# A change to a kernel

A Trainium2 kernel in raw Bass. Each change is traced through the code before it is run; then its result is given, and at the end why.

## The inputs

From the reference program:

~~~python
kernel_name = 'mk_decoder_postln_d2_seqx_r8_89e35b'
~~~

The reference program's inputs, by name, type and shape:

~~~text
x: float32 [32, 128, 128]
ctx_1024: float32 [32, 128, 128]
mask_BxS2_ff1: float32 [32, 128]
L0_attn_Wq: float32 [128, 128]
L0_attn_Wk: float32 [8, 128]
L0_attn_Wv: float32 [8, 128]
L0_xattn_Wq: float32 [128, 128]
L0_xattn_Wk: float32 [128, 128]
L0_xattn_Wv: float32 [128, 128]
L0_xattn_Wo: float32 [128, 128]
L0_ffn_wqkv: float32 [2, 128, 1536]
L0_ffn_q_scale: float32 [2, 64]
L0_ffn_k_scale: float32 [2, 64]
L0_ffn_wo: float32 [2, 512, 128]
L0_ffn_ln_g: float32 [2, 128]
L0_ffn_ln_b: float32 [2, 128]
L0_ffn_w1: float32 [2, 128, 682]
L0_ffn_b1: float32 [2, 682]
L0_ffn_w2: float32 [2, 341, 128]
L0_ffn_b2: float32 [2, 128]
L1_attn_W_kv_down: float32 [128, 128]
L1_attn_W_k_up: float32 [128, 128]
L1_attn_W_v_up: float32 [128, 128]
L1_attn_W_q: float32 [128, 128]
L1_attn_W_q_rope: float32 [128, 32]
L1_attn_W_k_rope: float32 [128, 32]
L1_attn_W_o: float32 [128, 128]
L1_xattn_wq: float32 [128, 128]
L1_xattn_wk: float32 [128, 128]
L1_xattn_wv: float32 [128, 128]
L1_xattn_ln_gamma: float32 [128]
L1_xattn_ln_beta: float32 [128]
L1_xattn_dense_w: float32 [128, 128]
L1_xattn_dense_b: float32 [128]
L1_ffn_in_proj_w: float32 [4, 384, 128]
L1_ffn_in_proj_b: float32 [4, 384]
L1_ffn_out_proj_w: float32 [4, 128, 128]
L1_ffn_out_proj_b: float32 [4, 128]
L1_ffn_ln1_w: float32 [4, 128]
L1_ffn_ln1_b: float32 [4, 128]
L1_ffn_lin1_w: float32 [4, 512, 128]
L1_ffn_lin1_b: float32 [4, 512]
L1_ffn_lin2_w: float32 [4, 128, 512]
L1_ffn_lin2_b: float32 [4, 128]
L1_ffn_ln2_w: float32 [4, 128]
L1_ffn_ln2_b: float32 [4, 128]
L1_ffn_gate_w: float32 [4, 128]
L1_ffn_gate_b: float32 [4]
~~~

## The kernel

This version passes the check below. Parts that the changes do not touch are left out, as marked.

~~~python
import numpy as np
import concourse.bass as bass
from concourse import mybir
F32 = mybir.dt.float32
F32R = mybir.dt.float32r
U32 = mybir.dt.uint32
BF16 = mybir.dt.bfloat16
ACT = mybir.ActivationFunctionType
ALU = mybir.AluOpType
AXX = mybir.AxisListType.X
B, S, D = 32, 128, 128
G = 4
NG = B // G
H, HD = 16, 8
HU = 4
NU = H // HU
LH, LD, WINDOW = 8, 64, 64
# ... lines 18 to 21 left out
E, DFF = 4, 512
# ... lines 23 to 29 left out
def bcast(ap, dim, n):
    a = ap.unsqueeze(dim)
    shape = list(a.shape)
    shape[dim] = n
    return a.broadcast_to(shape)
# ... lines 35 to 37 left out
        self.sem = nc.alloc_semaphore(name)
# ... lines 39 to 51 left out
        self.stats2 = self.new(nc, "stats2")
# ... lines 53 to 57 left out
        self.norm2 = self.new(nc, "norm2")
# ... lines 59 to 61 left out
        self.fin_added = self.new(nc, "fin_added")
        self.em_ready = self.new(nc, "em_ready")
        self.zm_ready = self.new(nc, "zm_ready")
        self.scaled = self.new(nc, "scaled")
        self.based = self.new(nc, "based")
# ... lines 67 to 77 left out
        self.res_added = self.new(nc, "res_added")
        self.fin_norm = self.new(nc, "fin_norm")
        self.fin_scaled = self.new(nc, "fin_scaled")
# ... lines 81 to 121 left out
        self.xn_ready = self.new(nc, "xn_ready")
        self.x_turned = self.new(nc, "x_turned")
        self.xt_ready = self.new(nc, "xt_ready")
        self.xt_kept = self.new(nc, "xt_kept")
        self.x_kept = self.new(nc, "x_kept")
        self.q_done = self.new(nc, "q_done")
# ... lines 128 to 132 left out
        self.stats = self.new(nc, "stats")
        self.means = self.new(nc, "means")
        self.spread = self.new(nc, "spread")
        self.vars = self.new(nc, "vars")
        self.rstd = self.new(nc, "rstd")
        self.nmean = self.new(nc, "nmean")
        self.summed = self.new(nc, "summed")
# ... lines 140 to 150 left out
        self.second = Memory()
        self.second.stats, self.second.means, self.second.spread = self.stats2, self.means2, self.spread2
        self.second.vars, self.second.rstd, self.second.nmean = self.vars2, self.rstd2, self.nmean2
# ... lines 154 to 159 left out
def pipeline(eng, n, depth, step):
    head = (depth - 1) + (depth - 1) % 2
    for k in range(head):
        step(k, k % 2, [0 <= k - d < n for d in range(depth)])
    with eng.Fori(head // 2, n // 2) as i:
        for p in range(2):
            step(i * 2 + p, p, [True] * depth)
    for k in range(n, n + depth - 1):
        step(k, k % 2, [0 <= k - d < n for d in range(depth)])
def rounds(eng, n, depth, unroll, step):
    head = depth - 1 + (n - depth + 1) % unroll
    off = head % unroll
    for k in range(head):
        step(k // unroll, k % unroll, [0 <= k - d < n for d in range(depth)])
    with eng.Fori(head // unroll, (n - off) // unroll) as i:
        for p in range(unroll):
            step(i, p + off, [True] * depth)
    for k in range(n, n + depth - 1):
        step(k // unroll, k % unroll, [0 <= k - d < n for d in range(depth)])
def written_out(n, depth, unroll, step):
    for k in range(n + depth - 1):
        step(k // unroll, k % unroll, [0 <= k - d < n for d in range(depth)])
class Item:
    def __init__(self, i, q, lag):
        turn, self.at = divmod(q - lag, RING)
        self.round = i + turn
        self.b = self.round * RING + self.at
# ... lines 187 to 190 left out
def dyn(start, size):
    return slice(start, start + size) if isinstance(start, int) else bass.ds(start, size)
# ... lines 193 to 198 left out
CONSTS = [("ident", D), ("kmask", HU), ("kmask_wide", HU), ("qmask", NU), ("qmask_wide", 2), ("shift", S),
          ("ones", D), ("blocks_sel", D + H), ("qcos", LD), ("qsin", LD), ("kcos", LD), ("ksin", LD),
          ("ropecos", S), ("ropesin", S), ("minus_half", 16), ("place", 4 * H), ("block", HD), ("lower", E * E),
# ... lines 202 to 221 left out
        def _(dve):
            dve.memset(ones, -1.0)
            dve.memset(m.Kd.bitcast(F32), 0.0).then_inc(s.preset.sem, 1)
            dve.memset(m.QB[:, 0].bitcast(F32), 0.0)
        @block.gpsimd
        def _(pool):
            pool.memset(m.Qd.bitcast(F32), 0.0)
            pool.memset(m.QB[:, 1].bitcast(F32), 0.0)
        @block.sync
        def _(sp):
            sp.wait_ge(*s.preset(1))
            sp.dma_start(m.Kd[15:128:16].bitcast(F32), ones).then_inc(s.preset.sem, 16)
            sp.wait_ge(*s.preset(17))
# ... lines 235 to 237 left out
def attention(nc, m, s, *, causal, scale, w_out, target):
    LAG_S, LAG_M, LAG_T, LAG_MIX, LAG_O, LAG_W, LAG_X = 3, 4, 5, 6, 7, 8, 9
    DEPTH_A = LAG_X + 1
    NC = B // 2
# ... lines 242 to 246 left out
    with nc.Block() as block:
# ... lines 248 to 256 left out
            def step(i, q, on):
                if on[LAG_M]:
                    t = Item(i, q, LAG_M)
                    sp.wait_ge(*s.m_ready(t.b + 1))
                    sp.dma_start(m.QB[15:32:16, t.par].rearrange("p r j s -> p (r j s)").bitcast(F32),
                                 m.MS[:, t.par, :]).then_inc(s.m_stacked[t.par].sem, 16)
                if on[1] and q % 2 == 1:
                    load(Item(i, q, 1))
# ... lines 265 to 415 left out
        def _(dve):
# ... lines 417 to 426 left out
            def step(i, q, on):
# ... lines 428 to 434 left out
                if on[LAG_X]:
# ... lines 436 to 443 left out
                    dst = x if target == "x" else m.QT[:, dyn(t.b * S, S)]
# ... lines 445 to 473 left out
def wide_attention(nc, m, s, *, causal, scale, wide, w_out, target):
    with nc.Block() as block:
        @block.vector
        def _(dve):
            dve.memset(m.VSW[:, :, :, HD + 1:32], 0.0)
            dve.memset(m.VSW[:, :, :, HD:HD + 1], 1.0)
    kmask = m.c("kmask_wide") if wide else m.c("kmask")
    with nc.Block() as block:
# ... lines 482 to 507 left out
            def step(k, p, on):
                if on[0]:
                    stage(k, p)
                if on[1] and not wide:
                    pool.wait_ge(*s.mixed((k - 2) * NU))
                    pool.tensor_copy(m.VSW[:, 1 - p, :, 0:HD],
                                     m.V[:, dyn(k - 1, 1), :, :].rearrange("p a h d -> p (a h) d")
                                     ).then_inc(s.v_staged.sem, 1)
# ... lines 516 to 599 left out
        def _(dve):
# ... lines 601 to 625 left out
            def divide(b, p):
# ... lines 627 to 629 left out
                dve.tensor_tensor(m.ON[:, p, :].rearrange("p (h d) -> p h d", h=H), o[:, :, 0:HD],
                                  bcast(m.rs[:, :], 2, HD), ALU.mult).then_inc(s.divided.sem, 1)
            def add(b, p):
                x = m.X[:, dyn(b, 1), :].rearrange("p a d -> p (a d)")
                if w_out is not None:
                    dve.wait_ge(*s.projected(b + 1))
                    src = m.ps[7][:, 0:D]
                else:
                    dve.wait_ge(*s.divided(b + 1))
                    src = m.ON[:, p, :]
                dst = x if target == "x" else m.QT[:, dyn(b * S, S)]
                dve.tensor_tensor(dst, src, x, ALU.add).then_inc(s.added.sem, 1)
# ... lines 642 to 658 left out
                    divide(k - 4, p)
                if on[2]:
                    shift(k - 2, 2)
                    shift(k - 2, 3)
            pipeline(dve, B, 6, step)
    s.close(hi_ready=B, lo_ready=B, staged=B, v_staged=B, scored=NU * B, maxed=NU * B, shifted=NU * B, exped=NU * B, turned=NU * B,
# ... lines 665 to 671 stand in the diff
    dve.wait_ge(*s.stats(g + 1))
    st = m.st[:, p, 0:n, :]
    dve.tensor_tensor(m.df[:, p, 0:n], st[:, :, 1], st[:, :, 4], ALU.subtract)
    dve.tensor_tensor(m.sm[:, p, 0:n], st[:, :, 1], st[:, :, 4], ALU.add)
# ... lines 676 to 681 stand in the diff
    dve.scalar_tensor_tensor(m.ve[:, p, 0:n], m.cv[:, p, 0:n], 1.0 / D, m.dd[:, p, 0:n], ALU.mult,
                             ALU.add).then_inc(s.vars.sem, 1)
def ln_apply(dve, m, s, g, p, n, src, dst):
    dve.wait_ge(*s.rstd(g + 1))
    dve.scalar_tensor_tensor(m.nm[:, p, 0:n], m.sm[:, p, 0:n], -0.5, m.rv[:, p, 0:n], ALU.mult,
                             ALU.mult).then_inc(s.nmean.sem, 1)
# ... lines 688 to 693 stand in the diff
    pool.tensor_tensor(m.rv[:, p, 0:n], m.ve[:, p, 0:n], m.c("minus_half")[:, 0:n], ALU.pow).then_inc(s.rstd.sem, 1)
def project(nc, m, s, *, ln, source, ctx, wq, wk, wv, bq=None, bk=None, bv=None, keep=False):
    v_at = 3 if ln else 1
    with nc.Block() as block:
        if ctx is not None:
            @block.sync
            def _(sp):
                def step(g, p, on):
                    sp.wait_ge(*s.v_done(g - 1))
                    sp.dma_start(m.CT[:, p, :], ctx[:, dyn(g * G * S, G * S)]).then_inc(s.ct_loaded[p].sem, 16)
                pipeline(sp, NG, 1, step)
        @block.gpsimd
        def _(pool):
            def step(k, p, on):
                if on[0]:
                    if source == "xt":
                        pool.wait_ge(*s.v_done(k - 1))
                        pool.tensor_copy(m.XT[:, p, :], m.XTA[:, dyn(k * G * S, G * S)]).then_inc(s.xt_ready.sem, 1)
                    elif ln:
                        rstd_on(pool, m, s, k, p, G)
                    else:
                        pool.wait_ge(*s.x_turned(k - 1))
                        pool.tensor_copy(m.XN[:, p], m.X[:, dyn(k * G, G), :]).then_inc(s.xn_ready.sem, 1)
                if on[1]:
                    g, q = k - 1, 1 - p
                    x = m.X[:, dyn(g * G, G), :]
                    if ln:
                        pool.wait_ge(*s.xn_ready(g + 1))
                        pool.tensor_copy(x, m.XN[:, q]).then_inc(s.x_kept.sem, 1)
                    if keep:
                        pool.wait_ge(*s.xt_ready(g + 1))
                        pool.tensor_copy(m.XTA[:, dyn(g * G * S, G * S)], m.XT[:, q, :]).then_inc(s.xt_kept.sem, 1)
            pipeline(pool, NG, 2, step)
        @block.tensor
        def _(pe):
            def turn(g, p):
                pe.wait_ge(*s.xn_ready(g + 1))
                pe.wait_ge(*s.xt_ready(g - 1))
                for j in range(G):
                    last = pe.transpose(m.ps[p][:, j * S:(j + 1) * S], m.XN[:, p, j, :], m.c("ident"))
                last.then_inc(s.x_turned.sem, 1)
            def keys_values(g, p, src):
                pe.wait_ge(*s.k_ready(g - 1))
                pe.matmul(m.ps[4 + p][:, :], wk, src[:, p, :], start=True, stop=True).then_inc(s.k_done.sem, 1)
# ... lines 738 to 742 left out
            def step(k, p, on):
                if source == "x" and on[0]:
                    turn(k, p)
                if on[1]:
                    g, q = k - 1, 1 - p
                    if ctx is not None:
                        pe.wait_ge(s.ct_loaded[q].sem, (k - 1 - q) * 8 + 16 + s.ct_loaded[q].base)
                        keys_values(g, q, m.CT)
                    pe.wait_ge(*s.xt_ready(g + 1))
                    pe.wait_ge(*s.q_ready(g - 1))
                    pe.matmul(m.ps[2 + q][:, :], wq, m.XT[:, q, :], start=True, stop=True).then_inc(s.q_done.sem, 1)
                    if ctx is None:
                        keys_values(g, q, m.XT)
            pipeline(pe, NG, 2, step)
        @block.scalar
        def _(act):
            def step(k, p, on):
# ... lines 760 to 766 left out
                if on[1]:
# ... lines 768 to 772 left out
                    else:
                        act.activation(m.QT[:, cols], m.ps[2 + q][:, :], ACT.Identity,
                                       bias=bq).then_inc(s.q_ready.sem, 1)
# ... lines 776 to 778 left out
                    else:
                        act.activation(m.KT[:, cols], m.ps[4 + q][:, :], ACT.Identity,
                                       bias=bk).then_inc(s.k_ready.sem, 1)
# ... lines 782 to 809 left out
    s.close(q_done=NG, k_done=NG, v_done=NG, q_ready=NG, k_ready=NG, v_ready=NG, xt_ready=NG)
    if source == "x":
        s.close(xn_ready=NG, x_turned=NG)
    if ln:
        s.close(stats=NG, means=NG, spread=NG, vars=NG, rstd=NG, nmean=NG, x_kept=NG)
# ... lines 815 to 819 left out
def local_attention(nc, m, s, d):
# ... lines 821 to 826 left out
        def _(dve):
            for i, (co, si, sc, factor) in enumerate((("qcos", "qsin", "qs", 8.0), ("kcos", "ksin", "ks", 1.0))):
                sc = m.w(f"f{d}_{sc}")
                dve.scalar_tensor_tensor(fields.straight[:, i, :], m.c(co), factor, sc, ALU.mult, ALU.mult)
                dve.scalar_tensor_tensor(fields.swapped[:, i, 0:half], m.c(si)[:, 0:half], factor, sc[:, half:LD],
                                         ALU.mult, ALU.mult)
                dve.scalar_tensor_tensor(fields.swapped[:, i, half:LD], m.c(si)[:, half:LD], factor, sc[:, 0:half],
                                         ALU.mult, ALU.mult)
        @block.gpsimd
        def _(pool):
            pool.memset(fields.HT[:, :, 0:1], 0.0)
            pool.memset(fields.least[:, :], 1e-24)
            pool.memset(fields.V[:, :, :, LD:LD + 1], 1.0)
    with nc.Block() as block:
# ... lines 841 to 860 left out
                                       m.c("minus_half")[:, 0:2 * LH], ALU.pow).then_inc(s.powered.sem, 1)
# ... lines 862 to 1021 left out
        def _(dve):
            def rotate(i, a, squared, used, rotated):
                dve.wait_ge(*squared(a + 1))
                dve.wait_ge(*used(a))
                src = m.ps[i][:, :].rearrange("p (h d) -> p h d", h=LH)
# ... lines 1027 to 1084 left out
def gated_mlp(nc, m, s, d):
# ... lines 1086 to 1088 left out
    NC = len(HCH)
    with nc.Block() as block:
        @block.gpsimd
        def _(pool):
            def step(g, p, on):
                pool.wait_ge(*s.xn_ready(g - 1))
                pool.tensor_copy(f.XS[:, p], m.X[:, dyn(g * G, G), :]).then_inc(s.xs_ready.sem, 1)
                rstd_on(pool, m, s, g, p, G)
            pipeline(pool, NG, 1, step)
# ... lines 1098 to 1131 left out
        def _(act):
            def step(k, p, on):
                if on[1]:
                    for c, (at, n) in enumerate(HCH):
                        u = (k - 1) * NC + c
                        act.wait_ge(*s.g_done(u + 1))
                        act.wait_ge(*s.gated(u - NC + 1))
                        act.activation(f.GT[0:n, c, :], m.ps[1 + c][0:n, :], ACT.Gelu,
                                       bias=b1[0:n, NC + c:NC + c + 1]).then_inc(s.gelued.sem, 1)
                if on[0]:
                    act.wait_ge(*s.x_turned(k + 1))
                    act.wait_ge(*s.a_done((k - 1) * NC))
                    act.activation(f.HT[:, p, :], m.ps[0][:, :], ACT.Identity, bias=lb,
                                   scale=lg).then_inc(s.xt_ready.sem, 1)
            pipeline(act, NG, 2, step)
        @block.vector
        def _(dve):
            def step(k, p, on):
                if on[0]:
# ... lines 1151 to 1154 left out
                    dve.wait_ge(*s.x_turned(k - 1))
# ... lines 1156 to 1158 left out
                for c, (at, n) in enumerate(HCH):
                    if on[0] and c == 1:
                        ln_apply(dve, m, s, k, p, G, lambda j: f.XS[:, p, j, :],
                                 lambda j: f.XN[:, p, j, :]).then_inc(s.xn_ready.sem, 1)
                    if on[2] and c == 1:
# ... lines 1164 to 1166 left out
                        x = m.X[:, dyn(g * G, G), :]
                        dve.tensor_tensor(x, m.ps[7][:, :].rearrange("p (j d) -> p j d", j=G), x,
                                          ALU.add).then_inc(s.added.sem, 1)
                    if on[1]:
# ... lines 1171 to 1173 left out
                        dve.wait_ge(*s.a_done(u + 1))
                        dve.wait_ge(*s.projected(k - 2))
                        dve.scalar_tensor_tensor(f.HH[0:n, q, c, :], m.ps[4 + c][0:n, :], b1[0:n, c:c + 1],
                                                 f.GT[0:n, c, :], ALU.add, ALU.mult).then_inc(s.gated.sem, 1)
            pipeline(dve, NG, 3, step)
    s.close(xs_ready=NG, biased=NG, stats=NG, means=NG, spread=NG, vars=NG, rstd=NG, nmean=NG, x_shifted=NG,
# ... lines 1180 to 1217 stand in the diff
                def step(g, p, on):
                    sp.wait_ge(*s.xn_ready(g + 1))
                    sp.dma_start(out[dyn(g * G, G), :, :].rearrange("b s d -> s b d"),
                                 m.X[:, dyn(g * G, G), :]).then_inc(s.stored.sem, 16)
                pipeline(sp, NG, 1, step)
                sp.wait_ge(*s.stored(16 * NG))
    s.close(stats=NG, means=NG, spread=NG, vars=NG, rstd=NG, nmean=NG, xn_ready=NG)
    if add is not None:
        s.close(summed=NG)
def project_latent(nc, m, s):
    f = Memory()
    (f.XN, f.SUM, f.XT, f.CT, f.PART, f.STR
     ) = carve(m.ring, [(2, G, D), (G, D), (2, G * S), (2, G * S), (2, G * S), (2, 2, G * S)])
    weights = {0: m.w("m_q"), 1: m.w("m_k")}
    with nc.Block() as block:
        @block.gpsimd
        def _(pool):
# ... lines 1235 to 1242 left out
            def step(k, p, on):
                if on[0]:
                    pool.wait_ge(*s.xn_ready(k))
                    pool.tensor_tensor(f.SUM[:, :, :], m.X[:, dyn(k * G, G), :], m.XR[:, dyn(k * G, G), :],
                                       ALU.add).then_inc(s.summed.sem, 1)
                    rstd_on(pool, m, s, k, p, G)
                if on[1]:
                    add_up(k - 1, 0)
                    add_up(k - 1, 1)
            pipeline(pool, NG, 2, step)
        @block.tensor
        def _(pe):
            def step(k, p, on):
                g, q = k - 1, 1 - p
                if on[1]:
                    pe.wait_ge(*s.xt_ready(g + 1))
# ... lines 1259 to 1282 left out
        def _(act):
            def step(k, p, on):
# ... lines 1285 to 1293 left out
                if on[0]:
                    act.wait_ge(*s.x_turned(k + 1))
                    act.wait_ge(*s.v_done(k - 1))
                    act.activation(f.XT[:, p, :], m.ps[p][:, :], ACT.Copy).then_inc(s.xt_ready.sem, 1)
                    act.wait_ge(*s.xn_ready(k + 1))
                    act.activation(m.X[:, dyn(k * G, G), :], f.XN[:, p], ACT.Copy).then_inc(s.x_kept.sem, 1)
            pipeline(act, NG, 2, step)
        @block.vector
        def _(dve):
            def rotate(g, which):
                for i in range(3):
                    dve.wait_ge(*s.unit_done(6 * g + 3 * which + i + 1))
                    dve.wait_ge(*s.rotated(4 * g - 2 + 2 * which))
                    dst = f.PART[:, which] if i == 0 else f.STR[:, which, i - 1]
                    dve.tensor_tensor(dst.rearrange("p (b s) -> p b s", b=G),
                                      m.ps[5 + i][:, :].rearrange("p (b s) -> p b s", b=G),
                                      bcast(m.c("ropesin" if i == 0 else "ropecos"), 1, G),
                                      ALU.mult).then_inc(s.unit_ready.sem, 1)
            def step(k, p, on):
                if on[0]:
                    dve.wait_ge(*s.summed(k + 1))
                    ln_stats(dve, m, s, k, p, G, lambda j: f.SUM[:, j, :], 1e-5)
                if on[1]:
                    rotate(k - 1, 0)
                if on[0]:
                    dve.wait_ge(*s.x_turned(k - 1))
                    dve.wait_ge(*s.x_kept(k - 1))
                    ln_apply(dve, m, s, k, p, G, lambda j: f.SUM[:, j, :],
                             lambda j: f.XN[:, p, j, :]).then_inc(s.xn_ready.sem, 1)
                if on[1]:
                    rotate(k - 1, 1)
            pipeline(dve, NG, 2, step)
    s.close(summed=NG, rotated=4 * NG, xn_ready=NG, x_kept=NG, c_done=NG, c_ready=NG, unit_done=6 * NG,
            unit_ready=6 * NG, v_done=NG, v_ready=NG, x_turned=NG, xt_ready=NG, stats=NG, means=NG, spread=NG,
            vars=NG, rstd=NG, nmean=NG)
def project_linear(nc, m, s, ctx):
    f = Memory()
    (f.XN, f.XT, f.CT, f.U
     ) = carve(m.ring, [(2, G, D), (2, G * S), (2, G * S), (2, 3 * G, D)])
    places = [m.QT, m.KT, m.XTA]
    with nc.Block() as block:
        @block.sync
        def _(sp):
            def step(g, p, on):
                sp.wait_ge(*s.v_done(g - 1))
                sp.dma_start(f.CT[:, p, :], ctx[:, dyn(g * G * S, G * S)]).then_inc(s.ct_loaded[p].sem, 16)
            pipeline(sp, NG, 1, step)
# ... lines 1341 to 1357 stand in the diff
                for j in range(G):
                    last = pe.matmul(m.ps[bank][:, j * D:(j + 1) * D], src[:, q, j * S:(j + 1) * S], w,
                                     start=True, stop=True)
                last.then_inc(done.sem, 1)
            def step(k, p, on):
                if on[1]:
                    g, q = k - 1, 1 - p
                    pe.wait_ge(*s.norm2(g - 1))
                    pe.wait_ge(*s.xt_ready(g + 1))
                    tokens(2 + q, f.XT, q, m.w("y_wq"), s.q_done)
                if on[0]:
                    pe.wait_ge(*s.norm2(k - 1))
# ... lines 1370 to 1372 left out
                    pe.wait_ge(*s.xn_ready(k + 1))
                    pe.wait_ge(*s.xt_ready(k - 1))
                    for j in range(G):
                        last = pe.transpose(m.ps[p][:, j * S:(j + 1) * S], f.XN[:, p, j, :], m.c("ident"))
                    last.then_inc(s.x_turned.sem, 1)
            pipeline(pe, NG, 2, step)
# ... lines 1379 to 1418 stand in the diff
def linear_attention(nc, m, s):
    N = D + H
    f = Memory()
    (f.Q, f.K, f.V1, f.QT, f.KV, f.ZM, f.AF, f.O, f.ON, f.DEN, f.RZ, f.EM
     ) = carve(m.ring, [(G, D), (G, D), (G, N), (2, G * S), (2, G, N), (G, H, HD), (G * S,), (G, D), (G, D),
        (G, H), (G, H), (G,)])
    spread = [a.rearrange("p (e b h n) -> p e b h n", e=HD, b=G, h=H)
              for a in (m.arena[:, 0:HD * G * S], m.XR.rearrange("p b d -> p (b d)"))]
    n2, eps = G // 2, 1e-6
# ... lines 1428 to 1430 left out
        def _(dve):
            dve.memset(f.V1[:, :, D:N], 1.0)
    with nc.Block() as block:
        @block.gpsimd
        def _(pool):
            def step(k, p, on):
                if on[0]:
# ... lines 1438 to 1444 left out
                    pool.tensor_tensor(f.K[:, :, :], f.K[:, :, :], bcast(f.EM[:, :], 2, D),
                                       ALU.mult).then_inc(s.v_staged.sem, 1)
                if on[3]:
# ... lines 1448 to 1450 left out
                    pool.tensor_tensor(f.ON[:, :, :], f.ON[:, :, :], bcast(m.w("y_gamma"), 1, G),
                                       ALU.mult).then_inc(s.fin_scaled.sem, 1)
# ... lines 1453 to 1497 left out
        def _(act):
            def step(k, p, on):
                if on[2]:
                    act.wait_ge(*s.at_turned(k - 1))
                    act.wait_ge(*s.projected(k - 2))
                    act.activation(f.AF[:, :], m.ps[5][:, :], ACT.Copy).then_inc(s.att_ready.sem, 1)
                if on[0]:
                    act.wait_ge(*s.q_done(k + 1))
                    act.wait_ge(*s.at_done(k - 1))
                    act.activation(f.QT[:, p, :], m.ps[0][:, :], ACT.Copy).then_inc(s.q_ready.sem, 1)
            pipeline(act, NG, 3, step)
# ... lines 1509 to 1531 left out
                                      bcast(m.c("block"), 1, G * H), ALU.mult).then_inc(s.zm_ready.sem, 1)
# ... lines 1533 to 1557 left out
                    dve.tensor_tensor(f.ON[:, :, :], f.ON[:, :, :], bcast(m.w("y_beta"), 1, G),
                                      ALU.add).then_inc(s.fin_based.sem, 1)
# ... lines 1560 to 1568 left out
def gates(nc, m, s):
# ... lines 1570 to 1575 left out
    with nc.Block() as block:
        @block.gpsimd
        def _(pool):
            pool.memset(m.XR[:, :, :], 0.0)
        @block.tensor
        def _(pe):
            pe.wait_ge(*s.g_steps(2))
            pe.matmul(m.ps[0][b, 0:E], f.MEAN[:, :], m.w("gate_w"), start=True, stop=True).then_inc(s.g_done.sem, 1)
            pe.wait_ge(*s.g_rows(1))
            pe.matmul(m.ps[1][:, 0:B * E], m.c("ones")[b, :], f.ROWS[b].rearrange("p b e -> p (b e)"), start=True,
                      stop=True).then_inc(s.g_done.sem, 1)
        @block.scalar
        def _(act):
            act.wait_ge(*s.g_steps(5))
            act.activation(f.EX[b], f.SH[b], ACT.Exp).then_inc(s.exped.sem, 1)
        @block.vector
        def _(dve):
# ... lines 1593 to 1595 left out
            dve.tensor_scalar(f.MEAN[:, :], f.SUM[:, :], 1.0 / S, None, ALU.mult).then_inc(s.g_steps.sem, 1)
            dve.wait_ge(*s.g_done(1))
            dve.tensor_tensor(f.L[b], m.ps[0][b, 0:E], m.w("gate_b")[b], ALU.add).then_inc(s.g_steps.sem, 1)
# ... lines 1599 to 1604 left out
            dve.tensor_tensor(f.SH[b], f.L[b], bcast(f.MX[b, 0], 1, E), ALU.subtract).then_inc(s.g_steps.sem, 1)
            dve.wait_ge(*s.g_compared(1))
            dve.tensor_tensor(f.EQL[b], f.EQ[b], m.c("lower")[b].rearrange("p (j i) -> p j i", j=E),
                              ALU.mult).then_inc(s.g_compared.sem, 1)
# ... lines 1609 to 1615 left out
            dve.scalar_tensor_tensor(f.GM[b], f.CNT[b], 1.5, f.EX[b], ALU.is_lt, ALU.mult).then_inc(s.g_compared.sem, 1)
# ... lines 1617 to 1620 left out
            dve.scalar_tensor_tensor(f.ROWS[b], bcast(f.GM[b], 1, B), f.ER[b, 0:1],
                                     m.c("seqsel")[b].rearrange("p (b e) -> p b e", b=B), ALU.mult,
                                     ALU.mult).then_inc(s.g_rows.sem, 1)
            dve.wait_ge(*s.g_done(2))
            dve.tensor_copy(m.G[:, :], m.ps[1][:, 0:B * E])
    s.close(g_steps=7, g_compared=5, g_rows=1, g_done=2, exped=1)
# ... lines 1627 to 1633 stand in the diff
    with nc.Block() as block:
        @block.vector
        def _(dve):
            dve.tensor_tensor(f.NB[:, :], w("n1b"), w("l2b"), ALU.add)
    with nc.Block() as block:
        @block.gpsimd
# ... lines 1640 to 1658 stand in the diff
                    pool.tensor_tensor(f.R[:, q], f.U[:, q], bcast(w("n1w"), 1, G), ALU.mult).then_inc(s.scaled.sem, 1)
# ... lines 1660 to 1665 stand in the diff
            def step(k, p, on):
                q = 1 - p
                if on[2]:
                    g = k - 2
                    pe.wait_ge(*s.h_ready((g + 1) * NC))
                    pe.wait_ge(*s.res_added(g - 1))
# ... lines 1672 to 1677 left out
                if on[1]:
                    g = k - 1
                    pe.wait_ge(*s.xt_ready(g + 1))
                    for c in range(NC):
                        pe.wait_ge(*s.h_ready(g * NC + c - NC + 1))
                        pe.matmul(m.ps[1 + c][:, :], w("l1")[:, c * D:(c + 1) * D], f.XT[:, q, :], start=True,
                                  stop=True).then_inc(s.h_done.sem, 1)
                if on[0]:
                    pe.wait_ge(*s.xn_ready(k + 1))
                    pe.wait_ge(*s.xt_ready(k))
                    for j in range(G):
                        last = pe.transpose(m.ps[0][:, j * S:(j + 1) * S], f.U[:, p, j, :], m.c("ident"))
                    last.then_inc(s.x_turned.sem, 1)
            pipeline(pe, NG, 3, step)
        @block.scalar
        def _(act):
            def step(k, p, on):
                if on[1]:
                    g, q = k - 1, 1 - p
                    act.wait_ge(*s.projected(g - 1))
                    for c in range(NC):
# ... lines 1699 to 1710 stand in the diff
                yb = lambda j: f.YB[:, p, j, :]
# ... lines 1712 to 1747 stand in the diff
        "means2", "spread2", "vars2", "rstd2", "nmean2")})
def carve(area, shapes):
    views, at = [], 0
    for dims in shapes:
        n = int(np.prod(dims))
        ap = area[:, at:at + n]
        names = "abcd"[:len(dims)]
        if len(dims) > 1:
            ap = ap.rearrange(f"p ({' '.join(names)}) -> p {' '.join(names)}", **dict(zip(names, dims)))
        views.append(ap)
        at += n
    assert at <= area.shape[1]
    return views
def local_buffers(area):
    C = LH * LD
    f = Memory()
    (f.straight, f.swapped, f.XS, f.HT, f.SQ, f.T1, f.T2, f.SS, f.RN, f.QN, f.QT, f.KT, f.V, f.PR, f.PT,
     f.ON, f.OT, f.least, f.most, f.bias
     ) = carve(area, [(2, LD), (2, LD), (2, D), (2, S), (2, C), (2, C), (2, C), (2, LH), (2, 2 * LH), (2, 2, C),
# ... lines 1767 to 1773 left out
def program(nc, x, ctx_t, weights, experts, consts, out):
# ... lines 1775 to 1778 left out
    m.X = sb("X", [S, B, D], F32)
    def c(name):
        at, n = CPLACE[name]
        return m.C[:, at:at + n]
    def w(name):
        at, n = WPLACE[name]
        return m.early[:, at:at + n] if at < WEARLY else m.W[:, at - WEARLY:at - WEARLY + n]
# ... lines 1786 to 1799 left out
    m.Y = m.QT.rearrange("p (b d) -> p b d", b=B)
    ring = sb("ring", [128, 7040], F32)
    m.ring = ring
# ... lines 1803 to 1816 left out
    m.ON = ring[:, 6144:6400].rearrange("p (a c) -> p a c", a=2)
# ... lines 1818 to 1820 left out
    small = sb("small", [128, 2 * (72 + 7 * 12) * 2], F32)
    m.small = small
# ... lines 1823 to 1825 left out
    m.XN = ring[:, 0:1024].rearrange("p (a b d) -> p a b d", a=2, b=G)
    m.XN2 = ring[:, 1024:2048].rearrange("p (a b d) -> p a b d", a=2, b=G)
    m.XT = ring[:, 2048:3072].rearrange("p (a c) -> p a c", a=2)
# ... lines 1829 to 1833 left out
    m.st, m.df, m.sm, m.cv, m.dd, m.ve, m.rv, m.nm = carve(small[:, 0:312], [(2, 3 * G, 6)] + 7 * [(2, 3 * G)])
    t = m.second = Memory()
    t.c = c
    t.st, t.df, t.sm, t.cv, t.dd, t.ve, t.rv, t.nm = carve(small[:, 312:624], [(2, 3 * G, 6)] + 7 * [(2, 3 * G)])
    m.G = sb("gates", [128, B * E], F32)
# ... lines 1839 to 1842 left out
    m.ps = [m.banks[:, i, :] for i in range(8)]
# ... lines 1844 to 1849 left out
        def _(sp):
            sp.dma_start(m.ring[:, 0:CCOLS - CKEPT], consts[:, CKEPT:CCOLS]).then_inc(w_loaded, 16)
            sp.dma_start(m.C[:, :], consts[:, 0:CKEPT]).then_inc(w_loaded, 16)
            sp.dma_start(m.X[:, :, :], x.rearrange("b s d -> s b d")).then_inc(x_loaded, 16)
            sp.dma_start(m.early, weights[:, 0:WEARLY]).then_inc(x_loaded, 16)
            sp.dma_start(m.W[:, :], weights[:, WEARLY:WCOLS]).then_inc(rest_loaded, 16)
            sp.wait_ge(x_loaded, 32)
        @block.gpsimd
        def _(pool):
            for sig in s.all:
                pool.sem_inc(sig.sem, CREDIT)
        @block.vector
        def _(dve):
            dve.memset(m.small[:, :], 0.0)
            dve.wait_ge(w_loaded, 32)
            dve.tensor_copy(m.ident_bf[:, :], m.c("ident"))
            dve.tensor_copy(m.causal_bf[:, :], m.ring[:, 0:S])
            dve.tensor_copy(m.band_bf[:, :], m.ring[:, S:2 * S]).then_inc(built, 1)
# ... lines 1868 to 1873 left out
    normalize(nc, m, s, keep_to=m.XR)
    with nc.Block() as block:
        @block.sync
        def _(sp):
            sp.wait_ge(rest_loaded, 16)
# ... lines 1879 to 1883 left out
        def _(sp):
            sp.dma_start(m.EW[:, 0, :], experts[0]).then_inc(e_loaded[0], 16)
# ... lines 1886 to 1893 left out
            def _(sp):
                if e + 1 < E:
                    sp.dma_start(m.EW[:, (e + 1) % 2, :], experts[e + 1]).then_inc(e_loaded[(e + 1) % 2], 16)
                sp.wait_ge(e_loaded[e % 2], 16 * (e // 2 + 1))
# ... lines 1898 to 1906 left out
    normalize(nc, m, s, add=m.XR, out=out)
# ... lines 1908 to 2024 left out
~~~

## The check

Each version is built for the chip and then run in the instruction-level simulator with its race detector on. The run must end, and the outputs must be finite and agree with the reference within bounds. A version can fail by a data race, a semaphore race, a deadlock, NaN or inf, wrong values, a read of memory that it has not written, or a refusal by the build. The simulator fills memory that was never written with NaN and refuses most reads of bytes that still belong to an earlier tile.

## Change 1, to the kernel above

~~~diff
--- before.py
+++ after.py
@@ -665,7 +665,7 @@
             pt_ready=NU * B, mixed=NU * B, oe_ready=B, o_turned=B, inverted=B, divided=B, added=B)
     if w_out is not None:
         s.close(on_turned=B, ot_ready=B, projected=B)
-def ln_stats(dve, m, s, g, p, n, src, eps):
+def ln_stats(dve, m, s, g, p, n, src, eps, halves=False):
     for j in range(n):
         last = dve.bn_stats(m.st[:, p, j, :], src(j))
     last.then_inc(s.stats.sem, 1)
@@ -676,6 +676,8 @@
     dve.scalar_tensor_tensor(m.cv[:, p, 0:n], st[:, :, 2], eps * D, st[:, :, 5], ALU.add,
                              ALU.add).then_inc(s.means.sem, 1)
     dve.wait_ge(*s.means(g + 1))
+    if halves:
+        dve.tensor_tensor(m.sm[:, p, 0:n], m.sm[:, p, 0:n], m.c("minus_half")[:, 0:n], ALU.mult)
     dve.scalar_tensor_tensor(m.dd[:, p, 0:n], m.df[:, p, 0:n], 0.25, m.df[:, p, 0:n], ALU.mult,
                              ALU.mult).then_inc(s.spread.sem, 1)
     dve.wait_ge(*s.spread(g + 1))
@@ -688,6 +690,18 @@
     dve.wait_ge(*s.nmean(g + 1))
     for j in range(n):
         last = dve.tensor_scalar(dst(j), src(j), m.rv[:, p, j:j + 1], m.nm[:, p, j:j + 1], ALU.mult, ALU.add)
+    return last
+def ln_halves(dve, m, s, g, p, n, src, eps):
+    dve.wait_ge(*s.nmean(g - 1))
+    ln_stats(dve, m, s, g, p, n, src, eps, halves=True)
+def ln_scales(pool, m, s, g, p, n):
+    rstd_on(pool, m, s, g, p, n)
+    pool.wait_ge(*s.rstd(g + 1))
+    pool.tensor_tensor(m.nm[:, p, 0:n], m.sm[:, p, 0:n], m.rv[:, p, 0:n], ALU.mult).then_inc(s.nmean.sem, 1)
+def ln_finish(act, m, s, g, p, n, src, dst):
+    act.wait_ge(*s.nmean(g + 1))
+    for j in range(n):
+        last = act.activation(dst(j), src(j), ACT.Identity, bias=m.nm[:, p, j:j + 1], scale=m.rv[:, p, j:j + 1])
     return last
 def rstd_on(pool, m, s, g, p, n):
     pool.wait_ge(*s.vars(g + 1))
@@ -1180,38 +1194,32 @@
             shift_in=NG, xn_ready=NG, x_turned=NG, xt_ready=NG, g_done=NG * NC, a_done=NG * NC, gelued=NG * NC,
             gated=NG * NC, projected=NG, added=NG)
 def normalize(nc, m, s, *, add=None, keep_to=None, out=None):
+    x = lambda g, j: m.X[:, dyn(g * G + j, 1), :].rearrange("p a d -> p (a d)")
     with nc.Block() as block:
         @block.gpsimd
         def _(pool):
-            def step(k, p, on):
-                if on[0] and add is not None:
-                    pool.wait_ge(*s.xn_ready(k - 1))
-                    pool.tensor_tensor(m.XN2[:, p], m.X[:, dyn(k * G, G), :], add[:, dyn(k * G, G), :],
-                                       ALU.add).then_inc(s.summed.sem, 1)
-                if on[1]:
-                    rstd_on(pool, m, s, k - 1, 1 - p, G)
-            pipeline(pool, NG, 2, step)
+            def step(g, p, on):
+                ln_scales(pool, m, s, g, p, G)
+            pipeline(pool, NG, 1, step)
         @block.vector
         def _(dve):
-            def tiles(g, p):
-                x = lambda j: m.X[:, dyn(g * G + j, 1), :].rearrange("p a d -> p (a d)")
-                return x, x if add is None else lambda j: m.XN2[:, p, j, :]
-            def step(k, p, on):
-                if on[0]:
-                    if add is not None:
-                        dve.wait_ge(*s.summed(k + 1))
-                    ln_stats(dve, m, s, k, p, G, tiles(k, p)[1], 1e-5)
-                if on[1]:
-                    x, src = tiles(k - 1, 1 - p)
-                    ln_apply(dve, m, s, k - 1, 1 - p, G, src, x).then_inc(s.xn_ready.sem, 1)
-            pipeline(dve, NG, 2, step)
-        if keep_to is not None:
-            @block.scalar
-            def _(act):
-                def step(g, p, on):
+            def step(g, p, on):
+                if add is not None:
+                    dve.wait_ge(*s.xn_ready(g - 1))
+                    dve.tensor_tensor(m.XN2[:, p], m.X[:, dyn(g * G, G), :], add[:, dyn(g * G, G), :],
+                                      ALU.add).then_inc(s.summed.sem, 1)
+                    dve.wait_ge(*s.summed(g + 1))
+                ln_halves(dve, m, s, g, p, G, (lambda j: x(g, j)) if add is None else (lambda j: m.XN2[:, p, j, :]), 1e-5)
+            pipeline(dve, NG, 1, step)
+        @block.scalar
+        def _(act):
+            def step(g, p, on):
+                ln_finish(act, m, s, g, p, G, (lambda j: x(g, j)) if add is None else (lambda j: m.XN2[:, p, j, :]),
+                          lambda j: x(g, j)).then_inc(s.xn_ready.sem, 1)
+                if keep_to is not None:
                     act.wait_ge(*s.xn_ready(g + 1))
                     act.activation(keep_to[:, dyn(g * G, G), :], m.X[:, dyn(g * G, G), :], ACT.Copy)
-                pipeline(act, NG, 1, step)
+            pipeline(act, NG, 1, step)
         if out is not None:
             @block.sync
             def _(sp):
@@ -1341,17 +1349,16 @@
         @block.gpsimd
         def _(pool):
             def step(k, p, on):
-                g, q = k - 1, 1 - p
-                if on[1]:
-                    rstd_on(pool, m.second, s.second, g, q, 3 * G)
-                if on[0]:
-                    rstd_on(pool, m, s, k, p, G)
-                if on[1]:
+                if on[0]:
+                    ln_scales(pool, m, s, k, p, G)
+                if on[2]:
+                    pool.wait_ge(*s.norm2(k - 1))
                     for i in range(3):
-                        u = f.U[:, q, i * G:(i + 1) * G]
-                        pool.wait_ge(*s.norm2(g + 1))
+                        u = f.U[:, p, i * G:(i + 1) * G]
                         pool.tensor_tensor(u, u, bcast(m.w("y_gamma"), 1, G), ALU.mult).then_inc(s.scaled.sem, 1)
-            pipeline(pool, NG, 2, step)
+                if on[1]:
+                    ln_scales(pool, m.second, s.second, k - 1, 1 - p, 3 * G)
+            pipeline(pool, NG, 3, step)
         @block.tensor
         def _(pe):
             def tokens(bank, src, q, w, done):
@@ -1379,40 +1386,43 @@
         @block.scalar
         def _(act):
             def step(k, p, on):
-                act.wait_ge(*s.x_turned(k + 1))
-                act.wait_ge(*s.q_done(k - 1))
-                act.activation(f.XT[:, p, :], m.ps[p][:, :], ACT.Copy).then_inc(s.xt_ready.sem, 1)
-                act.activation(m.X[:, dyn(k * G, G), :], f.XN[:, p], ACT.Copy).then_inc(s.x_kept.sem, 1)
-            pipeline(act, NG, 1, step)
+                if on[0]:
+                    act.wait_ge(*s.x_turned(k - 1))
+                    ln_finish(act, m, s, k, p, G, lambda j: m.X[:, dyn(k * G + j, 1), :].rearrange("p a d -> p (a d)"),
+                              lambda j: f.XN[:, p, j, :]).then_inc(s.xn_ready.sem, 1)
+                    act.wait_ge(*s.xn_ready(k + 1))
+                    act.activation(m.X[:, dyn(k * G, G), :], f.XN[:, p], ACT.Copy)
+                    act.wait_ge(*s.x_turned(k + 1))
+                    act.wait_ge(*s.q_done(k - 1))
+                    act.activation(f.XT[:, p, :], m.ps[p][:, :], ACT.Copy).then_inc(s.xt_ready.sem, 1)
+                if on[1]:
+                    g, q = k - 1, 1 - p
+                    act.wait_ge(*s.based(g - 1))
+                    qkv = lambda j: m.ps[2 + 2 * (j // G) + q][:, (j % G) * D:(j % G + 1) * D]
+                    ln_finish(act, m.second, s.second, g, q, 3 * G, qkv,
+                              lambda j: f.U[:, q, j, :]).then_inc(s.norm2.sem, 1)
+            pipeline(act, NG, 2, step)
         @block.vector
         def _(dve):
             def step(k, p, on):
                 x = lambda j: m.X[:, dyn(k * G + j, 1), :].rearrange("p a d -> p (a d)")
                 g, q = k - 1, 1 - p
                 qkv = lambda j: m.ps[2 + 2 * (j // G) + q][:, (j % G) * D:(j % G + 1) * D]
+                if on[0]:
+                    ln_halves(dve, m, s, k, p, G, x, 1e-5)
+                if on[3]:
+                    for i in range(3):
+                        dve.wait_ge(*s.scaled(3 * (k - 3) + i + 1))
+                        last = dve.tensor_tensor(
+                            places[i][:, dyn((k - 3) * G * S, G * S)].rearrange("p (b d) -> p b d", b=G),
+                            f.U[:, q, i * G:(i + 1) * G], bcast(m.w("y_beta"), 1, G), ALU.add)
+                    last.then_inc(s.based.sem, 1)
                 if on[1]:
                     dve.wait_ge(*s.q_done(g + 1))
-                    ln_stats(dve, m.second, s.second, g, q, 3 * G, qkv, 1e-6)
-                if on[0]:
-                    ln_stats(dve, m, s, k, p, G, x, 1e-5)
-                if on[2]:
-                    for i in range(3):
-                        dve.wait_ge(*s.scaled(3 * (k - 2) + i + 1))
-                        last = dve.tensor_tensor(
-                            places[i][:, dyn((k - 2) * G * S, G * S)].rearrange("p (b d) -> p b d", b=G),
-                            f.U[:, p, i * G:(i + 1) * G], bcast(m.w("y_beta"), 1, G), ALU.add)
-                    last.then_inc(s.based.sem, 1)
-                if on[0]:
-                    dve.wait_ge(*s.x_turned(k - 1))
-                    dve.wait_ge(*s.x_kept(k - 1))
-                    ln_apply(dve, m, s, k, p, G, x, lambda j: f.XN[:, p, j, :]).then_inc(s.xn_ready.sem, 1)
-                if on[1]:
-                    dve.wait_ge(*s.based(g - 1))
-                    ln_apply(dve, m.second, s.second, g, q, 3 * G, qkv,
-                             lambda j: f.U[:, q, j, :]).then_inc(s.norm2.sem, 1)
-            pipeline(dve, NG, 3, step)
+                    ln_halves(dve, m.second, s.second, g, q, 3 * G, qkv, 1e-6)
+            pipeline(dve, NG, 4, step)
     s.close(v_done=NG, k_done=NG, q_done=NG, norm2=NG, scaled=3 * NG, based=NG, xn_ready=NG, x_turned=NG,
-            xt_ready=NG, x_kept=NG, **{n: NG for n in ("stats", "means", "spread", "vars", "rstd", "nmean", "stats2",
+            xt_ready=NG, **{n: NG for n in ("stats", "means", "spread", "vars", "rstd", "nmean", "stats2",
                                                        "means2", "spread2", "vars2", "rstd2", "nmean2")})
     for q in range(2):
         s.ct_loaded[q].base += 16 * (NG // 2)
@@ -1627,7 +1637,7 @@
 def expert_mlp(nc, m, s, w, e):
     f = Memory()
     (f.YB, f.U, f.XT, f.R, f.O, f.ON, f.OW, f.NB
-     ) = carve(m.ring, [(2, G, D), (2, G, D), (2, G * S), (2, G, D), (G, D), (G, D), (G, D), (D,)])
+     ) = carve(m.ring, [(2, G, D), (2, G, D), (2, G * S), (2, G, D), (2, G, D), (G, D), (G, D), (D,)])
     HH = m.KT.rearrange("p (a c s) -> p a c s", a=2, c=DFF // D)
     NC = DFF // D
     ACC = m.XR
@@ -1640,19 +1650,17 @@
         def _(pool):
             def step(k, p, on):
                 g, q = k - 1, 1 - p
+                if on[0]:
+                    pool.wait_ge(*s.xn_ready(k - 1))
+                    pool.tensor_tensor(f.YB[:, p], m.Y[:, dyn(k * G, G), :], bcast(w("ob"), 1, G),
+                                       ALU.add).then_inc(s.summed.sem, 1)
                 if on[4]:
                     pool.wait_ge(*s.norm2(k - 3))
                     pool.wait_ge(*s.fin_based(k - 4))
                     pool.tensor_tensor(f.OW[:, :, :], f.ON[:, :, :], bcast(w("n2w"), 1, G),
                                        ALU.mult).then_inc(s.fin_scaled.sem, 1)
-                if on[1]:
-                    rstd_on(pool, m, s, g, q, G)
-                if on[0]:
-                    pool.wait_ge(*s.xn_ready(k - 1))
-                    pool.tensor_tensor(f.YB[:, p], m.Y[:, dyn(k * G, G), :], bcast(w("ob"), 1, G),
-                                       ALU.add).then_inc(s.summed.sem, 1)
                 if on[3]:
-                    rstd_on(pool, m.second, s.second, k - 3, q, G)
+                    ln_scales(pool, m.second, s.second, k - 3, q, G)
                 if on[1]:
                     pool.wait_ge(*s.xn_ready(g + 1))
                     pool.wait_ge(*s.res_added(g - 1))
@@ -1660,6 +1668,8 @@
                     pool.wait_ge(*s.scaled(g + 1))
                     pool.tensor_tensor(f.R[:, q], f.R[:, q], bcast(f.NB[:, :], 1, G), ALU.add
                                        ).then_inc(s.based.sem, 1)
+                if on[0]:
+                    ln_scales(pool, m, s, k, p, G)
             pipeline(pool, NG, 5, step)
         @block.tensor
         def _(pe):
@@ -1699,12 +1709,20 @@
                         act.wait_ge(*s.h_done(g * NC + c + 1))
                         act.activation(HH[:, q, c, :], m.ps[1 + c][:, :], ACT.Relu,
                                        bias=w("l1b")[:, c:c + 1]).then_inc(s.h_ready.sem, 1)
-                if on[0]:
+                if on[3]:
+                    act.wait_ge(*s.fin_scaled(k - 3))
+                    ln_finish(act, m.second, s.second, k - 3, 1 - p, G, lambda j: f.O[:, 1 - p, j, :],
+                              lambda j: f.ON[:, j, :]).then_inc(s.norm2.sem, 1)
+                if on[0]:
+                    act.wait_ge(*s.x_turned(k - 1))
+                    act.wait_ge(*s.scaled(k - 1))
+                    ln_finish(act, m, s, k, p, G, lambda j: f.YB[:, p, j, :],
+                              lambda j: f.U[:, p, j, :]).then_inc(s.xn_ready.sem, 1)
                     act.wait_ge(*s.x_turned(k + 1))
                     act.wait_ge(*s.h_done((k - 1) * NC))
                     act.activation(f.XT[:, p, :], m.ps[0][:, :], ACT.Identity, bias=w("n1bc"),
                                    scale=w("n1wc")).then_inc(s.xt_ready.sem, 1)
-            pipeline(act, NG, 2, step)
+            pipeline(act, NG, 4, step)
         @block.vector
         def _(dve):
             def step(k, p, on):
@@ -1712,36 +1730,28 @@
                 g = k - 2
                 if on[0]:
                     dve.wait_ge(*s.summed(k + 1))
-                    ln_stats(dve, m, s, k, p, G, yb, 1e-5)
-                if on[3]:
-                    dve.wait_ge(*s.fin_scaled(k - 2))
+                    ln_halves(dve, m, s, k, p, G, yb, 1e-5)
+                if on[4]:
+                    dve.wait_ge(*s.fin_scaled(k - 3))
                     dve.tensor_tensor(f.OW[:, :, :], f.OW[:, :, :], bcast(w("n2b"), 1, G),
                                       ALU.add).then_inc(s.fin_added.sem, 1)
                 if on[2]:
                     dve.wait_ge(*s.projected(g + 1))
                     dve.wait_ge(*s.based(g + 1))
-                    dve.wait_ge(*s.norm2(g))
-                    dve.tensor_tensor(f.O[:, :, :], m.ps[5 + p][:, :].rearrange("p (b d) -> p b d", b=G), f.R[:, p],
+                    dve.wait_ge(*s.norm2(g - 1))
+                    dve.tensor_tensor(f.O[:, p], m.ps[5 + p][:, :].rearrange("p (b d) -> p b d", b=G), f.R[:, p],
                                       ALU.add).then_inc(s.res_added.sem, 1)
-                if on[0]:
-                    dve.wait_ge(*s.x_turned(k - 1))
-                    dve.wait_ge(*s.scaled(k - 1))
-                    ln_apply(dve, m, s, k, p, G, yb, lambda j: f.U[:, p, j, :]).then_inc(s.xn_ready.sem, 1)
-                if on[2]:
-                    dve.wait_ge(*s.res_added(g + 1))
-                    ln_stats(dve, m.second, s.second, g, p, G, lambda j: f.O[:, j, :], 1e-5)
-                if on[3]:
-                    dve.wait_ge(*s.fin_added(k - 2))
+                if on[4]:
+                    dve.wait_ge(*s.fin_added(k - 3))
                     for j in range(G):
-                        acc = ACC[:, dyn((k - 3) * G + j, 1), :].rearrange("p a d -> p (a d)")
-                        last = dve.scalar_tensor_tensor(acc, f.OW[:, j, :], m.G[:, dyn(((k - 3) * G + j) * E + e, 1)],
+                        acc = ACC[:, dyn((k - 4) * G + j, 1), :].rearrange("p a d -> p (a d)")
+                        last = dve.scalar_tensor_tensor(acc, f.OW[:, j, :], m.G[:, dyn(((k - 4) * G + j) * E + e, 1)],
                                                         acc, ALU.mult, ALU.add)
                     last.then_inc(s.fin_based.sem, 1)
                 if on[2]:
-                    dve.wait_ge(*s.fin_scaled(g))
-                    ln_apply(dve, m.second, s.second, g, p, G, lambda j: f.O[:, j, :],
-                             lambda j: f.ON[:, j, :]).then_inc(s.norm2.sem, 1)
-            pipeline(dve, NG, 4, step)
+                    dve.wait_ge(*s.res_added(g + 1))
+                    ln_halves(dve, m.second, s.second, g, p, G, lambda j: f.O[:, p, j, :], 1e-5)
+            pipeline(dve, NG, 5, step)
     s.close(h_done=NG * NC, h_ready=NG * NC, **{n: NG for n in (
         "summed", "xn_ready", "scaled", "based", "norm2", "fin_scaled", "fin_added", "fin_based", "projected",
         "x_turned", "xt_ready", "res_added", "stats", "means", "spread", "vars", "rstd", "nmean", "stats2",
~~~

### Trace

1. Hunks in order.
- `ln_stats` gains `halves`: a multiply of `sm[p]` by `minus_half`, after the `means` wait.
- New `ln_halves` (DVE), `ln_scales` (Pool: `rv`, `nm`, `rstd`, `nmean`) and `ln_finish` (ACT: reads `nm` and `rv`).
- `normalize`: Pool runs `ln_scales`, DVE the optional sum and `ln_halves`, ACT `ln_finish` (in place when `add` is None) and the optional copy. All run at depth 1.
- `project_linear`: both norms use the new split, DVE depth becomes 4, Pool depth 3, and `x_kept` goes.
- `expert_mlp`: `f.O` becomes `(2, G, D)`; the finish moves to ACT; ACT depth becomes 4 and DVE depth 5.

2. Helper operands. `minus_half` has 16 columns, and n is 4 or 12, so it fits. It is already the exponent in `rstd_on`, so -0.5 is the value expected of it. `m.second` has `c` through `t.c = c`. The new multiply has all operands in SBUF. The first `sm` write precedes the `cv` instruction that increments `means`; DVE waits `means(g + 1)` before the multiply. The multiply precedes `dd` and `ve`, and `ve` increments `vars` only after the `spread` wait. Pool reads `sm` after `vars(g + 1)` and `rstd(g + 1)`. The value is sm·(-0.5)·rv, as in the old `ln_apply`. The arithmetic is unchanged.

3. Is reuse of the two parity slots safe on the DVE-to-Pool side? For group g, `ln_halves` waits `nmean(g - 1)`, so groups up to g-2 have had `nm` written, and Pool has read `ve` and `sm` of that slot. DVE may overwrite `sm[p]` and `ve[p]`. That wait covers these two buffers and says nothing about readers of `rv` and `nm`.

4. Who reads `rv` and `nm`? Formerly DVE did, in `ln_apply`, and the next `vars` on the same DVE queue came after it, following semaphore waits. Now ACT does: `bias=m.nm[:, p, j:j + 1], scale=m.rv[:, p, j:j + 1]`. The question is what keeps Pool from writing slot p for g+2 before ACT has finished g.

5. The first call is `normalize(nc, m, s, keep_to=m.XR)`, with `add` None. Depth 1 gives head 0 and a `Fori` of 4 rounds of two steps, g = 0..7.
- g=0: DVE waits `nmean(-1)`, met by the credit, then raises `vars` to 1. Pool writes `rv[0]`, `rstd` = 1, writes `nm[0]`, `nmean` = 1. ACT waits `nmean(1)` and begins four activations reading `rv[:, 0, j]` and `nm[:, 0, j]`.
- g=1: DVE waits `nmean(0)`; slot 1 is used.
- g=2: DVE waits `nmean(1)`, already met by Pool for group 0. It raises `vars` to 3. Pool waits `vars(3)` and writes `m.rv[:, 0, 0:4]`, then waits `rstd(3)` and writes `m.nm[:, 0, 0:4]`.
Ancestors of Pool's g=2 write: Pool's own earlier work and DVE's g=0..2. DVE in this call waits only on `nmean`, `stats`, `means` and `spread`, all raised by DVE or Pool. No ACT increment appears. ACT's only signal is `xn_ready`, and with `add` None neither Pool nor DVE waits on it. So ACT's read at g=0 and Pool's write at g=2 touch the same bytes of `m.small` unordered.

6. Could relative speed be an order? It is not one, and it does not lean that way: ACT spends four activations with pointer scale and bias, each at least 186 + 2·93 + 0.833·128, about 480 ns by the Trainium skill's ScalarE activation costs, plus a 512-element copy and perhaps a table load. Nothing stops DVE and Pool from running several groups ahead. A middle trip, g=5, repeats it: Pool writes slot 1 while ACT may still read group 3. At g=7 the partner is ACT's group 5. The finding is a write-after-read conflict on `rv` and `nm`, with no closing wait in the printed function, which is shown whole.

7. In the last call, `add=m.XR`, DVE waits `xn_ready(g - 1)` before the sum, so ACT's group g-2 is finished before `vars` for g. That guard exists only under `if add is not None`. `XN2[p]` is covered by the same wait. The out DMA waits `xn_ready(g + 1)`.

8. `project_linear`, first norm: can Pool reach `rv[p]` for k before ACT's k-2? DVE at step k-1 waits `q_done(k - 1)`; PE raises it for group k-2 after `xt_ready(k - 1)`, which ACT raises after its finish of k-2. This slot is ordered. Second norm: Pool waits `norm2(k - 1)` at step k before its second `ln_scales` for k-1, so ACT's k-3 is done. `U`: ACT waits `based(g - 1)` before rewriting; Pool scales group k-2 at parity p; DVE adds group k-3 at parity q. Banks 2 to 7 are rewritten after `norm2(g - 1)` or `norm2(k - 1)`. DVE stats precede ACT reads of the same bank through `nmean`. `XN[p]` waits `x_turned(k - 1)`, and the dropped `x_kept` reader is now ACT itself: its copy of group k-2 precedes its `xt_ready` for k-2, which PE waits for before it raises `x_turned` for group k-1, and ACT waits for that at step k-1.

9. Does `project_linear` deadlock? Pool at k needs `norm2` of k-2, from ACT's step k-1, which needs `nmean2` of k-2 from Pool's step k-1 and `based` of k-4 from DVE's step k-1. That one needs `scaled` of k-4 from Pool's step k-2. Each chain traced here goes backwards in k.

10. `expert_mlp`. Ring floats: 5·1024 + 2·512 + 128 = 6272, below 7040. Pool waits `xn_ready(g + 1)`, that is groups up to k-1, before `ln_scales` for k, so `rv[p]` of k-2 is free. For the second norm, `norm2(k - 3)` covers group k-4, hence k-5, ahead of the write for k-3. `O[p]` waits `norm2(g - 1)`. `ON`: ACT waits `fin_scaled(k - 3)`, so group k-4 has been read by Pool. `OW`: Pool waits `fin_based(k - 4)`. ACT's step k asks for `scaled(k - 1)`, from Pool's step k-1. No cycle appears here.

11. Weighing. Allocation and operands of the changed code look legal, and the waits in the other functions form no cycle. Step 5 is an absent order on every schedule of the `add`-less `normalize`, which a race detector should report at group 2 against group 0. Values may also be wrong if Pool overtakes ACT, but the unordered access comes first. The forecast is a data race on `m.rv` or `m.nm`.

Verdict before the run: it fails with a data race (chance of passing: 4 in 100).

### Result

The version failed with a data race.

~~~text
RaceCondition: Single-core race (core 0)
WRITE(small) without proper synchronization with prior op READ(small) which is Activation instruction #417, but this WRITE is only synchronized with Activation instructions through #416.
Prior Instruction I-7498 : ACT Activation out=[dt.float32@X_set:R[Activation_tmp_7496][[4096, 128], [1, 128]]] in=[dt.float32@X_set:R[Activation_tmp_7496][[4096, 128], [1, 128]], dt.float32@small_set+288:[[624, 128], [1, 1]], dt.float32@small_set+264:[[624, 128], [1, 1]], 0] func=ActivationFunctionType.Identity 
Current Instruction I-7354 :  PL TensorTensor wait:S[vars]>=R[Pool_tmp_7351] out=[dt.float32@small_set+264:[[624, 128], [1, 4]]] in=[dt.float32@small_set+240:[[624, 128], [1, 4]], dt.float32@C_set+1054:[[1286, 128], [1, 4]]] op=AluOpType.pow  update:S[rstd]++1
~~~

## Trying a fix

Step 5 found this: small_set+264 is `rv[:, 0]`, written by Pool's `pow`; prior I-7498, Activation #417, reads it plus `nm` at +288, from X to X, hence `normalize` without `add`. Only #416 is ordered. Pool must wait for group g-2's finish there; the other calls already have it.

~~~diff
--- before.py
+++ after.py
@@ -1200,4 +1200,5 @@
         def _(pool):
             def step(g, p, on):
+                pool.wait_ge(*s.xn_ready(g - 1))
                 ln_scales(pool, m, s, g, p, G)
             pipeline(pool, NG, 1, step)
~~~

`xn_ready(g - 1)` counts ACT's finishes through group g-2, whose last activation carries the increment, so both `rv` and `nm` of the slot are free before Pool writes them. The wait reaches two groups back, so it closes no cycle, and it takes no space. With `add` it repeats an order already present. The remaining risk is a second fault in `project_linear` or `expert_mlp` that the first one hid; their printed waits look complete, which weighs towards a pass. Chance of passing: 87 in 100.

The patched version passed the check.

The pass confirms that the wait removes the reported race and adds no deadlock under the check; the patched version was not run on a chip. It cures the fault. What it gives up is Pool running further ahead of ACT, the overlap that was unsafe. With `add` it repeats an order DVE already supplies. Moving DVE's `xn_ready(g - 1)` wait out of `if add is not None` would be another place, which no run tested.

## Why change 1 failed

The rule is the two-slot one, and it comes from the code: `rv` and `nm` of a slot may be rewritten once the reader from two groups back has finished. Before the change that reader was `ln_apply` on DVE, ahead of the later `vars` increment in the same queue, so Pool's `vars` wait covered it. A chip could be harmed: the Trainium skill's architecture page says engines run in parallel and synchronize only through semaphores, so ACT could scale a group with a later group's values (not run).

The trace in hindsight. The forecast was right, and step 5 decided it; step 7 saw that `xn_ready(g - 1)` stands only under `add`. The ring sum of 6272 floats and the 480 ns estimate (478.6) both recount. The result settles the ordering doubt of step 6. The failing run stopped in `normalize`, and the call of `project_linear` stands in left-out lines; the patched version passed with no wait added there, which agrees with step 8's order through `q_done(k - 1)` and `xt_ready`. That pass also supports the absence of a cycle in steps 9 and 10. No second fault showed.

To carry over. When the reader of a two-slot scale and bias moves to another engine, check on every branch that the write is ordered after that reader's signal from two groups back, by the writer's own wait or through another engine that waits for it, since a wait on the writer's own signal does not cover it.
